# A change to a kernel

A Trainium2 kernel in raw Bass. Each change is traced through the code before it is run; then its result is given, and at the end why.

## The inputs

From the reference program:

~~~python
kernel_name = 'mk_adj_ffn_d4_adj_256_5ec9c3'
~~~

The reference program's inputs, by name, type and shape:

~~~text
x: float32 [1024, 256]
adj: int32 [1024, 1024]
L0_gnn_neigh: float32 [1024, 256]
L0_gnn_edge_emb: float32 [100000, 32]
L0_gnn_Wx1: float32 [256, 32]
L0_gnn_bx1: float32 [32]
L0_gnn_Wx2: float32 [32, 32]
L0_gnn_bx2: float32 [32]
L0_gnn_Wn1: float32 [256, 32]
L0_gnn_bn1: float32 [32]
L0_gnn_Wn2: float32 [32, 32]
L0_gnn_bn2: float32 [32]
L0_gnn_We: float32 [32, 32]
L0_gnn_be: float32 [32]
L0_gnn_Wv: float32 [256, 128]
L0_gnn_bv: float32 [128]
L0_gnn_Wfe: float32 [32, 128]
L0_gnn_bfe: float32 [128]
L0_gnn_Wfx: float32 [256, 128]
L0_gnn_bfx: float32 [128]
L0_ffn_gate_w: float32 [256, 16]
L0_ffn_gate_b: float32 [16]
L0_ffn_w1: float32 [16, 256, 512]
L0_ffn_b1: float32 [16, 512]
L0_ffn_w2: float32 [16, 512, 256]
L0_ffn_b2: float32 [16, 256]
L0_ffn_gamma: float32 [256]
L0_ffn_beta: float32 [256]
L1_gnn_W: float32 [256, 256]
L1_gnn_a_src: float32 [4, 64]
L1_gnn_a_dst: float32 [4, 64]
L1_ffn_gate_w: float32 [256, 8]
L1_ffn_gate_b: float32 [8]
L1_ffn_W1: float32 [8, 256, 512]
L1_ffn_b1: float32 [8, 512]
L1_ffn_W2: float32 [8, 512, 256]
L1_ffn_b2: float32 [8, 256]
L2_gnn_w1: float32 [256, 256]
L2_gnn_w2: float32 [256, 256]
L2_gnn_w3: float32 [256, 256]
L2_gnn_bias: float32 [256]
L2_ffn_Wr: float32 [256, 8]
L2_ffn_W1s: float32 [256, 1024]
L2_ffn_b1s: float32 [1024]
L2_ffn_W2s: float32 [1024, 256]
L2_ffn_b2s: float32 [256]
L2_ffn_W1p: float32 [8, 256, 1024]
L2_ffn_b1p: float32 [8, 1024]
L2_ffn_W2p: float32 [8, 1024, 256]
L2_ffn_b2p: float32 [8, 256]
L3_gnn_W: float32 [256, 256]
L3_gnn_a: float32 [512, 1]
L3_gnn_wtrans: float32 [512, 256]
L3_ffn_gate_w: float32 [256, 16]
L3_ffn_gate_b: float32 [16]
L3_ffn_w1: float32 [16, 256, 512]
L3_ffn_w2: float32 [16, 256, 512]
L3_ffn_w3: float32 [16, 512, 256]
~~~

## The kernel

This version passes the check below. Parts that the changes do not touch are left out, as marked.

~~~python
import concourse.bass as bass
from concourse import mybir
from contextlib import ExitStack
P = 128
N = 1024
NT = N // P
D = 256
DC = D // P
EPS = 1e-5
MASKED = -1e30
UN_NARROW, UN_WIDE = 4, 2
HEAD = 2
def build(nc, A, out):
# ... lines 14 to 25 left out
    with top:
        def keep(name, shape, dt=F32):
            return top.enter_context(nc.sbuf_tensor(name, shape, dt))
# ... lines 29 to 32 left out
        ident = keep("ident", [P, P])
# ... lines 34 to 46 left out
        more = keep("more", [1, 1], I32)
        table = keep("table", [P, 32 + UN_NARROW], U32)
        dest = keep("dest", [P, 32], U32)
        own = keep("own", [P, 32])
# ... lines 51 to 56 left out
        class Phase:
            def __init__(self, name, side="left"):
                self.name, self.side, self.ctx = name, side, ExitStack()
            def __enter__(self):
                return self
            def sb(self, name, shape, dt=F32):
                return self.ctx.enter_context(nc.sbuf_tensor(f"{self.name}_{name}", shape, dt, side=self.side))
            def ps(self, name, shape, dt=F32):
                return self.ctx.enter_context(nc.psum_tensor(f"{self.name}_{name}", shape, dt))
            def sem(self, name):
                sems.append(nc.alloc_semaphore(f"{self.name}_{name}"))
                return sems[-1]
# ... lines 69 to 116 left out
        class RowNorm:
            def __init__(self, ph, tp):
                self.tp = tp
                self.linked, self.raised = ph.sem("norm_linked"), ph.sem("norm_raised")
                self.var_ready, self.rstd_ready = ph.sem("norm_var"), ph.sem("norm_rstd")
                self.xn_ready, self.turned, self.xnT_ready = ph.sem("norm_xn"), ph.sem("norm_turned"), ph.sem("norm_xnT")
# ... lines 123 to 137 left out
            def turn(self, pe, t):
                n = len(self.tp)
                pe.wait_ge(self.xn_ready, t + 1)
                if t >= n:
                    pe.wait_ge(self.xnT_ready, t - n + 1)
                for c in range(DC):
                    ins = nc.tensor.transpose(self.tp[t % n][:, c, :], xn[:, t, c * P:(c + 1) * P], ident[:, :])
                ins.then_inc(self.turned, 1)
# ... lines 146 to 149 left out
        class Front(RowNorm):
            def __init__(self, ph, E, gw_name, gb_name, tp, psl, batches=None, raised_here=(NT - 1,)):
                super().__init__(ph, tp)
                self.raised_here, self.links = raised_here, 0
                self.batches = batches or [[t] for t in range(NT)]
                self.E, self.gw_name, self.gb_name = E, gw_name, gb_name
                self.psl = psl
                self.gw = ph.sb("front_gw", [P, DC, E])
                self.gb = ph.sb("front_gb", [P, E]) if gb_name else None
                self.loaded = ph.sem("front_loaded")
                self.summed, self.ranked, self.stored = ph.sem("front_summed"), ph.sem("front_ranked"), ph.sem("front_stored")
                self.ALL = 32 if gb_name else 16
            def load(self, sp):
                sp.dma_start(self.gw[:, :, :], A[self.gw_name].rearrange("(c p) n -> p c n", p=P)).then_inc(self.loaded, 16)
                if self.gb_name:
                    sp.dma_start(self.gb[:, :], A[self.gb_name].unsqueeze(0).to_broadcast([P, self.E]))\
                        .then_inc(self.loaded, 16)
# ... lines 167 to 222 left out
        class WeightedSum:
            def __init__(self, ph, room):
                K = 2
                self.K = K
                self.yg = [room[t % len(room)][:, t // len(room) * K * D:(t // len(room) + 1) * K * D]
                           .rearrange("p (k d) -> p k d", d=D) for t in range(NT)]
                self.loaded = [ph.sem(f"y_loaded{t}") for t in range(NT)]
                self.ready = ph.sem("sum_ready")
            def load(self, sp):
                y_v = y_rows[0:self.K * N, :].rearrange("(k t p) d -> p t k d", p=P, t=NT)
                for t in range(NT):
                    sp.dma_start(self.yg[t], y_v[:, t, :, :]).then_inc(self.loaded[t], 16)
            def add(self, dve, link, t, acc, base):
                dve.wait_ge(self.loaded[t], 16)
                link(nc.vector.scalar_tensor_tensor(out=acc, in0=self.yg[t][:, 0, :], scalar=wts[:, 0, t:t + 1],
                                                    in1=base, op0=ALU.mult, op1=ALU.add))
                nc.vector.scalar_tensor_tensor(out=acc, in0=self.yg[t][:, 1, :], scalar=wts[:, 1, t:t + 1],
                                               in1=acc, op0=ALU.mult, op1=ALU.add).then_inc(self.ready, 1)
        class LastLayer:
            base, arena = x, None
# ... lines 243 to 246 left out
            def sync(self, sp):
                o_v = out.rearrange("(t p) d -> p t d", p=P)
                for t in range(NT):
                    sp.wait_ge(self.sums.ready, t + 1)
# ... lines 251 to 264 left out
        class Handover:
            base, arena = x, None
# ... lines 267 to 272 left out
            def rows(self, dve, link):
                for t in range(NT + 1):
                    if t < NT:
                        self.sums.add(dve, link, t, x[:, t, :], x[:, t, :])
                        dve.wait_ge(self.sums.ready, t + 1)
# ... lines 278 to 283 left out
        def constants_gpsimd(pool, iota_i, iota_pi, made):
# ... lines 285 to 288 left out
            link(nc.gpsimd.affine_select(out=ident[:, :], in_=ident[:, :], compare_op=ALU.not_equal, fill=1.0,
                                         base=0, pattern=[[-1, P]], channel_multiplier=1))
            link(nc.gpsimd.memset(before_b[:, :], 1.0))
            link(nc.gpsimd.affine_select(out=before_b[:, :], in_=before_b[:, :], compare_op=ALU.is_gt, fill=0.0,
                                         base=0, pattern=[[1, P]], channel_multiplier=-1))
# ... lines 294 to 315 left out
        def attention(block, ph, heads, slope, lowest, rows, rest, values, width, finish,
# ... lines 317 to 321 left out
            pT = [ph.sb(f"pT{n}", [P, NT, P]) for n in range(2)]
            small = ph.sb("small", [P, 4, units])
            gm, bent, b1, b2 = (small[:, n, :] for n in range(4))
# ... lines 325 to 328 left out
            sloped, shifted, turned = ph.sem("sloped"), ph.sem("shifted"), ph.sem("turned")
# ... lines 330 to 335 left out
            def _(dve):
# ... lines 337 to 346 left out
                def shift(u):
                    dve.wait_ge(sloped, u + 1)
                    if u >= 2:
                        dve.wait_ge(turned, 2 * (u - 1))
# ... lines 351 to 371 left out
            def _(pool):
                link = linker(pool, pool_done)
                for u in range(units):
# ... lines 375 to 379 left out
                    nc.gpsimd.tensor_tensor(b2[:, c], b1[:, c], rest[:, c], ALU.subtract).then_inc(biased, 1)
# ... lines 381 to 385 left out
            def _(act):
# ... lines 387 to 392 left out
                def exp_of(u):
                    for hf in range(2):
                        act.wait_ge(turned, 2 * u + hf + 1)
# ... lines 396 to 418 left out
            def _(pe):
                if "tensor" in extra:
                    extra["tensor"](pe)
                def turn(u):
                    pe.wait_ge(shifted, u + 1)
                    for hf in range(2):
                        if u >= deep:
                            pe.wait_ge(exped, 2 * (u - deep) + hf + 1)
                        for c in range(hf * NT // 2, (hf + 1) * NT // 2):
                            ins = nc.tensor.transpose(tp[u % deep][:, c, :], lm[u % 2][:, c * P:(c + 1) * P],
                                                      ident[:, :])
                        ins.then_inc(turned, 1)
                def weigh(u):
                    k, part = divmod(u, group)
# ... lines 433 to 455 left out
        def attend(block, ph, front, heads, slope, lowest, rows, rest, values, width, finish, scores, done, free=0,
                   settle=None, more=(), group=1, behind=4, wait=0):
# ... lines 458 to 555 left out
        def graph0(gate_of):
            HID, OUT, ED = 32, 128, 32
            with Phase("g0") as ph:
# ... lines 559 to 564 left out
                with Phase("p0") as pp:
# ... lines 566 to 612 left out
                    def _(sp):
                        sp.dma_start(x[:, :, :], A["x"].rearrange("(t p) d -> p t d", p=P)).then_inc(x_loaded, 16)
# ... lines 615 to 619 left out
                        for t in range(NT):
                            sp.dma_start(adj[:, t, :], A["adj"][t * P:(t + 1) * P, :]).then_inc(adj_loaded[t], 16)
# ... lines 622 to 773 left out
        class BeforeGraph1(Handover):
            H, DH, SLOPE, EARLY = 4, 64, 0.2, 5
            base = xn
            def __init__(self, ph):
                H, DH = self.H, self.DH
                self.rest = ph.sb("rest", [P, NT, H])
                self.dst = ph.sb("dst", [P, H, N])
                self.V = ph.sb("V", [P, NT, H, DH + 1])
                self.w = ph.sb("w", [P, DC, D])
                self.wr = ph.sb("wr", [P, DC, D])
                self.a = ph.sb("a", [P, DC, 2])
                self.a_parted, self.parted = ph.sb("a_parted", [P, DC, 2, 2]), ph.sem("parted")
                self.wa = ph.sb("wa", [P, DC, H])
                self.wab = ph.sb("wab", [P, DC, H, P])
                self.weights_loaded, self.post_loaded = ph.sem("weights_loaded"), ph.sem("post_loaded")
                self.shifted = ph.sem("shifted")
                self.folded, self.spread = ph.sem("folded"), ph.sem("spread")
                self.columns, self.valued = ph.sem("columns"), ph.sem("valued")
                self.columns_kept, self.values_kept = ph.sem("columns_kept"), ph.sem("values_kept")
# ... lines 793 to 803 left out
            def prefetch(self, sp):
                sp.dma_start(self.w[:, :, :], A["L1_gnn_WT"].rearrange("(c p) n -> p c n", p=P)).then_inc(self.weights_loaded, 16)
                sp.dma_start(self.wr[:, :, :], A["L1_gnn_W"].rearrange("(c p) n -> p c n", p=P)).then_inc(self.weights_loaded, 16)
                sp.dma_start(self.a[:, :, :].rearrange("p c k -> p (c k)"), A["L1_gnn_aT"]).then_inc(self.weights_loaded, 16)
                for dst, name in ((self.gamma, "L0_ffn_gamma"), (self.beta, "L0_ffn_beta")):
                    sp.dma_start(dst[:, :], A[name].unsqueeze(0).to_broadcast([P, D])).then_inc(self.post_loaded, 16)
# ... lines 810 to 824 left out
            def tensor(self, pe):
# ... lines 826 to 834 left out
                pe.wait_ge(self.sums.ready, 1)
# ... lines 836 to 843 left out
            def project(self, pe, t):
                H = self.H
# ... lines 846 to 853 left out
                ins.then_inc(self.columns, 1)
# ... lines 855 to 868 left out
            def scalar(self, act):
                H, DH, SLOPE = self.H, self.DH, self.SLOPE
                nc.scalar.activation(spent[:, :], power[:, 0, :], ACT.Exp)
                def keep(t):
                    act.wait_ge(self.columns, t + 1)
                    nc.scalar.activation(self.dst[:, :, t * P:(t + 1) * P], self.pd[t % 2][:, :, :], ACT.Copy)\
                        .then_inc(self.columns_kept, 1)
                    act.wait_ge(self.valued, t + 1)
                    ins = nc.scalar.activation(self.rest[:, t, :], self.pv[t % 2][:, D:D + H], ACT.Copy, scale=1.0 - SLOPE)
                    if t < self.EARLY:
                        ins = self.keep_values(self.pv[t % 2][:, 0:D], t)
                    ins.then_inc(self.values_kept, 1)
# ... lines 881 to 885 left out
            def vector_idle(self, dve):
                H, DH = self.H, self.DH
# ... lines 888 to 890 left out
                for k in range(2):
                    part = slice(k * DH, (k + 1) * DH)
# ... lines 893 to 895 left out
            def vector(self, dve):
# ... lines 897 to 901 left out
                def summed(t):
                    z = self.z[:, t, :]
                    self.sums.add(dve, link, t, z, xn[:, t, 0:D])
                    dve.wait_ge(self.sums.ready, t + 1)
# ... lines 906 to 930 left out
        def graph1(before, gate_of):
            H, DH, SLOPE = before.H, before.DH, before.SLOPE
            rest, dst, V = before.rest, before.dst, before.V
            with Phase("g1") as ph:
                r, part = ph.sb("r", [P, NT, H, 1]), [ph.sb(f"part{n}", [P, H, DH]) for n in range(2)]
# ... lines 936 to 955 left out
                attend(block, ph, front, H, SLOPE, lambda u: False, lambda u: dst[:, u % H, :],
                          rest[:, :, :].rearrange("p t h -> p (t h)"),
                          lambda u, c: V[:, c, u % H, :], DH + 1, finish, None, lambda t: (t + 1) * H + 4,
                       more={"tensor": project, "scalar_first": place}, group=H, behind=5, wait=2)
        class BeforeGraph2(Handover):
            KINDS, AHEAD = 3, 1
            def __init__(self, ph):
                KINDS, size = self.KINDS, NT * self.KINDS * D
                self.arena = ph.sb("arena", [P, size], F32R)[:, :]
                self.high = ph.sb("high", [P, NT, KINDS, D], F32R)
                self.low = self.arena.rearrange("p (t v d) -> p t v d", t=NT, v=KINDS)
                self.w, self.bias = ph.sb("w", [P, DC, KINDS, D]), ph.sb("bias", [P, D])
                self.adjT = [ph.sb(f"adjT{n}", [P, NT, P], I32) for n in range(2)]
                self.mask = [ph.sb(f"mask{n}", [P, KINDS, NT, P], F32R) for n in range(2)]
                self.pso = [ph.ps(f"pso{n}", [P, D]) for n in range(2)]
                self.loaded, self.masked = ph.sem("loaded"), ph.sem("masked")
                self.adjT_loaded = [ph.sem(f"adjT_loaded{n}") for n in range(2)]
                self.multiplied, self.rounded, self.split = ph.sem("multiplied"), ph.sem("rounded"), ph.sem("split")
# ... lines 974 to 977 left out
            def prefetch(self, sp):
                for v in range(self.KINDS):
                    sp.dma_start(self.w[:, :, v, :], A[f"L2_gnn_w{v + 1}"].rearrange("(c p) n -> p c n", p=P))\
                        .then_inc(self.loaded, 16)
                sp.dma_start(self.bias[:, :], A["L2_gnn_bias"].unsqueeze(0).to_broadcast([P, D])).then_inc(self.loaded, 16)
# ... lines 983 to 1001 left out
            def tensor(self, pe):
                pe.wait_ge(self.loaded, 16 * (self.KINDS + 1))
# ... lines 1004 to 1025 left out
            def scalar(self, act):
                for t in range(NT + 1):
                    if t < NT:
                        self.norm.place(act, t)
                    if t >= 1:
                        act.wait_ge(self.multiplied, t)
                        pair, last = self.psh[(t - 1) % 2]
                        nc.scalar.activation(self.high[:, t - 1, 0:2, :], pair, ACT.Copy)
                        nc.scalar.activation(self.high[:, t - 1, 2:3, :], last, ACT.Copy).then_inc(self.rounded, 1)
# ... lines 1035 to 1038 left out
            def vector(self, dve):
                link = linker(dve, self.linked)
                def lower(t):
                    dve.wait_ge(self.rounded, t + 1)
                    pair, last = self.psh[t % 2]
# ... lines 1044 to 1046 left out
                for t in range(NT + 3):
                    if 1 <= t <= NT:
                        self.norm.norm(dve, t - 1)
                    if t < NT:
                        self.sums.add(dve, link, t, x[:, t, :], x[:, t, :])
                        dve.wait_ge(self.sums.ready, t + 1)
# ... lines 1053 to 1055 left out
        def graph2(before, gate_of, own_weights):
            first = before.AHEAD
            with Phase("g2") as ph:
# ... lines 1059 to 1061 left out
                masked, summed, added, biased = ph.sem("masked"), ph.sem("summed"), ph.sem("added"), ph.sem("biased")
                vd, own_loaded = ph.sem("vd"), ph.sem("own_loaded")
# ... lines 1064 to 1066 left out
                def _(sp):
                    for t in range(2, NT):
# ... lines 1069 to 1071 left out
                        if t == 3:
                            front.load(sp)
                            for buf, src in own_weights:
                                sp.dma_start(buf, src).then_inc(own_loaded, 16)
                    front.store(sp)
                @block.tensor
                def _(pe):
                    for t in range(NT):
                        if t >= 2:
                            pe.wait_ge(masked, t - 1)
                            pe.wait_ge(added, t - 1)
                        if t >= first:
                            for c in range(NT):
                                ins = before.product(t, c)
                            ins.then_inc(summed, 1)
# ... lines 1087 to 1102 left out
                def _(dve):
# ... lines 1104 to 1107 left out
                    for t in range(NT):
                        if t >= 1 and t + 1 < NT:
                            dve.wait_ge(adjT_loaded[(t + 1) % 2], 16 * ((t + 1) // 2))
                            if t > first:
                                dve.wait_ge(summed, t - first)
# ... lines 1113 to 1117 left out
                        if t >= first:
                            dve.wait_ge(summed, t + 1 - first)
                        nc.vector.tensor_tensor(x[:, t, :], x[:, t, :], before.pso[t % 2][:, :], ALU.add).then_inc(added, 1)
                        dve.wait_ge(added, t + 1)
# ... lines 1122 to 1127 left out
        class BeforeGraph3(Handover):
            EARLY = NT // 2
            def __init__(self, ph, room):
                self.V = room
                self.projected, self.placed = ph.sem("projected"), ph.sem("placed")
                self.rest = ph.sb("rest", [P, NT, 2])
                self.dst = ph.sb("dst", [P, 2, N])
                self.wt = ph.sb("wt", [P, DC, 2, D])
                self.wT = ph.sb("wT", [P, DC, D])
                self.a = ph.sb("a", [P, 2, DC])
                self.wa = ph.sb("wa", [P, DC, 2])
                self.wab = ph.sb("wab", [P, DC, P])
                self.weights_loaded, self.wt_loaded = ph.sem("weights_loaded"), ph.sem("wt_loaded")
                self.folded, self.spread = ph.sem("folded"), ph.sem("spread")
                self.columns, self.owns, self.kept = ph.sem("columns"), ph.sem("owns"), ph.sem("dst_kept")
# ... lines 1143 to 1148 left out
            def prefetch(self, sp):
                sp.dma_start(self.wT[:, :, :], A["L3_gnn_WT"].rearrange("(f p) d -> p f d", p=P)).then_inc(self.weights_loaded, 16)
                sp.dma_start(self.a[:, :, :].rearrange("p k f -> p (k f)"), A["L3_gnn_aT"]).then_inc(self.weights_loaded, 16)
# ... lines 1152 to 1156 left out
            def tensor(self, pe):
# ... lines 1158 to 1166 left out
                for t in range(NT + 1):
                    if t < NT:
                        self.norm.turn(pe, t)
                    if t >= 1:
# ... lines 1171 to 1175 left out
                        if t % (NT // 2) == 0:
                            ins.then_inc(self.columns, 1)
# ... lines 1178 to 1210 left out
            def keep(self, act, hf):
                act.wait_ge(self.columns, hf + 1)
                ps, q = self.half(hf)
                nc.scalar.activation(self.dst[:, 0, q], ps, ACT.Copy).then_inc(self.kept, 1)
            def vector(self, dve):
# ... lines 1216 to 1225 left out
                for hf in range(2):
                    dve.wait_ge(self.kept, hf + 1)
# ... lines 1228 to 1233 left out
        def graph3(before, gate_of):
            SLOPE = 0.2
            rest, dst, V = before.rest, before.dst, before.V
            with Phase("g3") as ph:
# ... lines 1238 to 1282 left out
                attend(block, ph, front, 2, SLOPE, lambda u: u % 2 == 1, lambda u: dst[:, u % 2, :],
# ... lines 1284 to 1286 left out
                       more={"tensor": project, "scalar_early": place, "scalar_step": scalar_step,
                             "scalar_end": lambda act: exp_step(NT - 1, act), "vector_step": vector_step,
                             "vector_end": lambda dve, link: elu(NT - 1, dve, link)})
        def gate(ph, L, E, all_probs, un, function, spare, room, dense):
# ... lines 1291 to 1295 left out
            both = ph.sb("both", [P, NT + 1, E], BF16)
            filled, tiles = ph.sb("filled", [P, E], U32), ph.sb("tiles", [P, E], U32)
            base = ph.sb("base", [P, E])
# ... lines 1299 to 1326 left out
            tiles_known, rows_known, turns_known = ph.sem("tiles_known"), ph.sem("rows_known"), ph.sem("turns_known")
# ... lines 1328 to 1356 left out
            def scalar_column(act):
                act.wait_ge(on_tiles, 1)
                nc.scalar.activation(token[:, :, 1, :], on_tile[:, :, :], ACT.Copy, scale=iota_p[:, :]).then_inc(weighted, 1)
                nc.scalar.activation(spent[:, :], power[:, 0, :], function)
            links = []
            def vector_onehots(dve):
# ... lines 1363 to 1372 left out
            def vector_slots(dve):
# ... lines 1374 to 1383 left out
                nc.vector.tensor_scalar(more[:, :], turns[0:1, :], float(-HEAD), None, ALU.add).then_inc(turns_known, 1)
# ... lines 1385 to 1395 left out
            def vector_tiles(dve):
# ... lines 1397 to 1402 left out
            def vector_columns(dve):
                link = links[0]
# ... lines 1405 to 1415 left out
            def vector_rows(dve):
                link = links[0]
# ... lines 1418 to 1421 left out
                nc.vector.tensor_scalar(table[:, 0:R], row[:, :], N - 1, None, ALU.bitwise_and).then_inc(rows_known, 1)
            def vector_experts(dve):
                link = links[0]
                link(nc.vector.tensor_reduce(et[:, :], past[:, :, :], AX.X, ALU.add))
                nc.vector.tensor_scalar(etab[0:1, 0:R], et[:, :], float(E - 1), None, ALU.min).then_inc(tiles_known, 1)
            def vector_dest(dve):
                link = linker(dve, ph.sem("dest_linked"))
                link(nc.vector.scalar_tensor_tensor(out=none[:, :], in0=row[:, :], scalar=0.0, in1=own[:, 0:R],
# ... lines 1430 to 1435 stand in the diff
                else:
                    link(nc.vector.tensor_scalar(den[:, 1, :], den[:, 0, :], 1.0, None, ALU.add))
                link(nc.vector.reciprocal(wts[:, 0, :], den[:, 1, :]))
                link(nc.vector.tensor_tensor(wts[:, 1, :], den[:, 0, :], wts[:, 0, :], ALU.mult))
                if dense:
                    for k in range(2):
                        ins = nc.vector.tensor_tensor(nth[:, k, :, :], oh[:, k, :, :], bc(wts[:, k, :].unsqueeze(2), [P, NT, E]),
                                                      ALU.mult)
                    link(ins)
# ... lines 1445 to 1451 stand in the diff
                self.E, self.name, self.pT = E, name, pT
                self.rows, self.turned_rows = ph.sb("dense", [P, NT, E]), ph.sb("denseT", [E, N])
                self.b2 = ph.sb("b2", [E, D])
                self.ready, self.turned, self.kept = ph.sem("dense_ready"), ph.sem("dense_turned"), ph.sem("dense_kept")
                self.loaded, self.summed, self.added = ph.sem("b2_loaded"), ph.sem("bias_summed"), ph.sem("bias_added")
            def load(self, sp):
                sp.dma_start(self.b2[:, :], A[self.name][0:self.E, :]).then_inc(self.loaded, 16)
            def turn(self, pe, n):
                if n >= 2:
                    pe.wait_ge(self.kept, n - 1)
                for part in range(DC):
                    ins = nc.tensor.transpose(self.pT[n % 2][0:self.E, part, :], self.rows[:, n * DC + part, :], ident[:, :])
                ins.then_inc(self.turned, 1)
            def keep(self, act):
                for n in range(NT // DC):
                    act.wait_ge(self.turned, n + 1)
                    nc.scalar.activation(self.turned_rows[:, n * DC * P:(n + 1) * DC * P].rearrange("e (c q) -> e c q", c=DC),
                                         self.pT[n % 2][0:self.E, :, :], ACT.Copy).then_inc(self.kept, 1)
            def sum(self, pe):
                pe.wait_ge(self.loaded, 16)
                pe.wait_ge(self.kept, NT // DC)
                for t in range(NT):
                    if t >= 2:
                        pe.wait_ge(self.added, t - 1)
                    nc.tensor.matmul(self.pT[t % 2][:, :, :].rearrange("p c q -> p (c q)"), self.turned_rows[:, t * P:(t + 1) * P],
                                     self.b2[:, :], start=True, stop=True).then_inc(self.summed, 1)
                pe.wait_ge(self.added, NT)
            def add(self, dve, target):
                for t in range(NT):
# ... lines 1481 to 1486 stand in the diff
                self.h_hi, self.h_lo, self.w2_hi, self.w2_lo, self.ys = h_hi, h_lo, w2_hi, w2_lo, ys
                self.loaded = loaded
                self.risen, self.ready, self.rounded = ph.sem("own_risen"), ph.sem("own_ready"), ph.sem("own_rounded")
                self.split, self.fallen, self.kept = ph.sem("own_split"), ph.sem("own_fallen"), ph.sem("own_kept")
                self.w_rounded, self.w_split = ph.sem("own_w_rounded"), ph.sem("own_w_split")
            def rise(self, pe, k):
                F = self.FC * P
                if k == 0:
                    pe.wait_ge(self.loaded, 48)
                if k >= 2:
                    pe.wait_ge(self.ready, k - 1)
                for f in range(self.FC):
                    for c in range(DC):
                        ins = nc.tensor.matmul(self.pH[k % 2][:, f, :], w1_own[:, c * F + f * P:c * F + (f + 1) * P],
                                               xnT[:, c, k * P:(k + 1) * P], start=(c == 0), stop=(c == DC - 1))
                ins.then_inc(self.risen, 1)
            def fall(self, pe, k):
                pe.wait_ge(self.w_split, 1)
                pe.wait_ge(self.split, k + 1)
                if k >= 2:
                    pe.wait_ge(self.kept, k - 1)
                m = k % 2
                for f in range(self.FC):
                    for n, (h, w) in enumerate(((self.h_hi, self.w2_hi), (self.h_hi, self.w2_lo), (self.h_lo, self.w2_hi))):
                        ins = nc.tensor.matmul(self.pY[m][:, :], h[m][:, f, :], w[:, f * D:(f + 1) * D],
                                               start=(f == 0 and n == 0), stop=(f == self.FC - 1 and n == 2))
                ins.then_inc(self.fallen, 1)
            def clear(self, pe, b):
                if b == 1:
                    pe.wait_ge(self.ready, NT)
            def round_weights(self, act):
                act.wait_ge(self.loaded, 48)
                nc.scalar.activation(self.w2_hi[:, :], w2_own[:, :], ACT.Copy).then_inc(self.w_rounded, 1)
            def activate(self, act, k):
# ... lines 1521 to 1528 left out
                ins.then_inc(self.ready, 1)
                act.wait_ge(self.ready, k + 1)
                nc.scalar.activation(self.h_hi[m][:, :, :], self.hT[m], ACT.Copy).then_inc(self.rounded, 1)
# ... lines 1532 to 1540 left out
            def end(self, dve, k):
                m = k % 2
                dve.wait_ge(self.fallen, k + 1)
                nc.vector.tensor_tensor(self.ys[m][:, :], self.pY[m][:, :], b2_own[:, :], ALU.add).then_inc(self.kept, 1)
                dve.wait_ge(self.kept, k + 1)
                nc.vector.tensor_tensor(x[:, k, :], x[:, k, :], self.ys[m][:, :], ALU.add)
        def experts(L, E, F, kind, all_probs, own_loaded, w1_name, w2_name, b2_name, after):
            UN = un = UN_WIDE if own_loaded else UN_NARROW
            T = loop_tiles(E, UN)
            FC = F // P
            up = 2 if kind == "silu" else 1
            function = {"relu": ACT.Relu, "gelu": ACT.Gelu, "silu": ACT.Silu}[kind]
            W1C = up * DC * F + (0 if kind == "silu" else FC)
            LEAST = 2 * N // P // UN
            LAG = UN + (2 if own_loaded else 1)
            with Phase(f"r{L}") as pr, Phase(f"e{L}") as ph:
                pT = [pr.ps(f"pT{n}", [P, DC, P]) for n in range(2)]
# ... lines 1558 to 1566 stand in the diff
                ys = [ph.sb(f"ys{n}", [P, D]) for n in range(UN)]
                idx = [ph.sb(f"idx{n}", [P, 1], U32) for n in range(UN)]
                if after.arena is None:
                    h_hi, h_lo = ([ph.sb(f"{k}{n}", [P, FC, P], F32R) for n in range(2)] for k in ("h_hi", "h_lo"))
                    w2_hi, w2_lo = ([ph.sb(f"{k}{n}", [P, FC * D], F32R) for n in range(2)] for k in ("w2_hi", "w2_lo"))
                else:
                    W2C, HC = FC * D, FC * P
                    w2_hi, w2_lo = ([after.arena[:, n * W2C:(n + 1) * W2C] for n in (2 * k, 2 * k + 1)] for k in range(2))
                    h_hi, h_lo = ([after.arena[:, 4 * W2C + n * HC:4 * W2C + (n + 1) * HC].rearrange("p (f q) -> p f q", q=P)
# ... lines 1576 to 1578 left out
                if own_loaded:
# ... lines 1580 to 1590 left out
                turned, xsT_ready = ph.sem("turned"), ph.sem("xsT_ready")
# ... lines 1592 to 1594 left out
                after.attach(ph, sums, pT, pY, pH)
                block = ph.block()
                w1_v, w2_v = A[w1_name], A[w2_name]
                def loop(eng, step):
                    eng.wait_ge(turns_known, 1)
                    further = eng.value_load(more[0:1, 0:1], min_val=LEAST - HEAD, max_val=T // UN - HEAD)
# ... lines 1601 to 1608 left out
                own = OwnTiles(ph, FC, function, pH, pY, hT, h_hi, h_lo, w2_hi[1], w2_lo[1], ys, own_loaded) if own_loaded else None
                def before(i, b, by):
                    return i + (b - by) // UN, (b - by) % UN
                def early(i, b, n):
                    return isinstance(i, int) and UN * i + b < n
                @block.sync
# ... lines 1615 to 1626 stand in the diff
                    def step(i, b):
                        t = UN * i + b
                        e = sp.value_load(etab[0:1, bass.ds(t, 1)], min_val=0, max_val=E - 1)
                        if early(i, b, UN):
                            sp.wait_ge(w1_loaded[b], 16)
# ... lines 1632 to 1647 left out
                    sums.load(sp)
                    after.sync(sp)
                @block.gpsimd
                def _(pool):
# ... lines 1652 to 1658 left out
                    def load(i, b):
                        t = UN * i + b
                        if not early(i, b, UN):
                            pool.wait_ge(turned, t - UN + 1)
                        pool.wait_ge(idx_ready, t + 1)
                        pool.nop(nofuse=True)
                        pool.indirect_dma_start(out=xs[b][:, :], out_offset=None, in_=xn_rows[:, :],
                                                in_offset=bass.IndirectOffsetOnAxis(ap=idx[b][:, :], axis=0))\
                            .then_inc(xs_loaded[b], 16)
                    def step(i, b):
                        load(i, b)
# ... lines 1670 to 1676 left out
                    after.gpsimd(pool)
                @block.tensor
                def _(pe):
                    def turn(i, b):
                        t = UN * i + b
                        pe.wait_ge(xs_loaded[b], 16 * (i + 1))
                        if not early(i, b, 2):
                            pe.wait_ge(xsT_ready, t - 1)
                        for c in range(DC):
                            ins = nc.tensor.transpose(pT[b % 2][:, c, :], xs[b][:, c * P:(c + 1) * P], ident[:, :])
                        ins.then_inc(turned, 1)
                    def rise(i, b):
                        t = UN * i + b
                        pe.wait_ge(w1_loaded[b], 16 * (i + 2))
# ... lines 1691 to 1696 stand in the diff
                                ins = nc.tensor.matmul(pH[b % 2][:, f, :], w1[b][:, at:at + P], xsT[b % 2][:, c, :],
                                                       start=(c == 0), stop=(c == DC - 1))
                        ins.then_inc(h_summed, 1)
                    def fall(i, b):
                        t = UN * i + b
                        pe.wait_ge(w2_split, t + 1)
                        pe.wait_ge(h_split, t + 1)
                        if own and early(i, b, UN):
                            pe.wait_ge(own.kept, NT - 1 + b)
# ... lines 1706 to 1708 left out
                        for f in range(FC):
                            for n, (h, w) in enumerate(((h_hi, w2_hi), (h_hi, w2_lo), (h_lo, w2_hi))):
                                ins = nc.tensor.matmul(pY[m][:, :], h[m][:, f, :], w[m][:, f * D:(f + 1) * D],
                                                       start=(f == 0 and n == 0), stop=(f == FC - 1 and n == 2))
                        ins.then_inc(y_summed, 1)
                    def step(i, b):
                        second = early(i, b, 2) and not early(i, b, 1) and not own
                        if second:
                            rise(*before(i, b, 1))
                        turn(i, b)
                        if own and early(i, b, UN):
                            own.clear(pe, b)
                        if not early(i, b, 1) and not second:
                            rise(*before(i, b, 1))
                        if own and early(i, b, 2) and b == 1:
                            own.fall(pe, NT - 1)
# ... lines 1725 to 1727 left out
                    if own:
                        for k in range(NT):
                            own.rise(pe, k)
                            if k == 0:
                                ranks(pe)
                            if k > 0:
                                own.fall(pe, k - 1)
                            if k == 4:
                                table_of_pairs(pe)
# ... lines 1737 to 1756 stand in the diff
                    def step(i, b):
                        t = UN * i + b
                        act.wait_ge(w2_loaded[b], 16 * (i + 2))
                        if own and early(i, b, UN):
                            act.wait_ge(own.fallen, NT - 1 + b)
                            act.wait_ge(own.split, NT - 1 + b)
                        if not early(i, b, 2):
                            act.wait_ge(y_summed, t - 1)
                        nc.scalar.activation(w2_hi[b % 2][:, :], w2[b][:, :], ACT.Copy).then_inc(w2_rounded, 1)
                        act.wait_ge(h_summed, t + 1)
                        if kind == "silu":
                            if not early(i, b, 2):
                                act.wait_ge(h_ready, t - 1)
                            nc.scalar.activation(sg[b % 2][:, :, :], pH[b % 2][:, 0:FC, :], function)\
                                .then_inc(h_gated, 1)
                        else:
                            if not early(i, b, 2):
                                act.wait_ge(h_split, t - 1)
                            for f in range(FC):
                                b1 = w1[b][:, DC * F + f:DC * F + f + 1]
                                ins = nc.scalar.activation(hT[b % 2][:, f, :], pH[b % 2][:, f, :],
                                                           function, bias=b1)
                            ins.then_inc(h_ready, 1)
                        act.wait_ge(h_ready, t + 1)
                        nc.scalar.activation(h_hi[b % 2][:, :, :], hT[b % 2], ACT.Copy).then_inc(h_rounded, 1)
                    exps, slots, column = gate_scalar
                    exps(act)
                    if own:
                        own.round_weights(act)
                        for k in range(NT):
                            own.activate(act, k)
                            if k == 1:
                                slots(act)
                            if k == 2:
                                column(act)
# ... lines 1792 to 1799 stand in the diff
                def _(dve):
                    def copy(i, b):
                        t = UN * i + b
                        dve.wait_ge(turned, t + 1)
                        if not early(i, b, 2):
                            dve.wait_ge(h_summed, t - 1)
                        nc.vector.tensor_copy(xsT[b % 2][:, :, :], pT[b % 2][:, :, :]).then_inc(xsT_ready, 1)
# ... lines 1807 to 1809 left out
                    def product(i, b):
# ... lines 1811 to 1814 left out
                        nc.vector.tensor_tensor(hT[b % 2], sg[b % 2][:, :, :], pH[b % 2][:, FC:2 * FC, :],
# ... lines 1816 to 1824 left out
                    def end(i, b):
# ... lines 1826 to 1830 left out
                        nc.vector.tensor_copy(ys[b][:, :], pY[b % 2][:, :]).then_inc(y_ready, 1)
                    def step(i, b):
# ... lines 1833 to 1838 left out
                        if own and early(i, b, 2) and b == 1:
                            own.end(dve, NT - 1)
                        if not early(i, b, 2):
                            end(*before(i, b, 2))
                    def first_rows(dve):
# ... lines 1844 to 1862 stand in the diff
                        product(last, UN - 1)
# ... lines 1864 to 1871 stand in the diff
            experts(L, E, F, kind, all_probs, own_loaded, f"w1_{L}", f"w2_{L}", f"b2_{L}" if b2 else None, after)
        def layer_end():
            nc.clear_and_free_semaphores(sems)
            sems.clear()
# ... lines 1876 to 1884 left out
        ffn(1, 8, 512, "gelu", before2, all_probs=True)
        layer_end()
        with Phase("own") as po:
# ... lines 1888 to 1890 left out
            own_weights = [(w1_own[:, :], A["w1_2"][8, :, :]), (w2_own[:, :], A["w2_2"][8, :, :]),
                           (b2_own[:, :], A["b2_2"][8, :].unsqueeze(0).to_broadcast([P, D]))]
            own_loaded = graph2(before2, (8, "L2_ffn_Wr", None), own_weights)
# ... lines 1894 to 1901 left out
def _arrays(inputs):
# ... lines 1903 to 1905 left out
    def rows(w):
# ... lines 1907 to 1932 left out
def kernel(**inputs):
# ... lines 1934 to 1938 left out
    A = {n: nc.dram_tensor(n + "_in", v.shape, mybir.dt.from_np(v.dtype), kind="ExternalInput").ap()
# ... lines 1940 to 1944 left out
~~~

## The check

Each version is built for the chip and then run in the instruction-level simulator with its race detector on. The run must end, and the outputs must be finite and agree with the reference within bounds. A version can fail by a data race, a semaphore race, a deadlock, NaN or inf, wrong values, a read of memory that it has not written, or a refusal by the build. The simulator fills memory that was never written with NaN and refuses most reads of bytes that still belong to an earlier tile.

## Change 1, to the kernel above

~~~diff
--- before.py
+++ after.py
@@ -1430,6 +1430,8 @@
                                                     op0=ALU.is_equal, op1=ALU.mult))
                 nc.vector.scalar_tensor_tensor(out=dest[:, 0:R], in0=row[:, :], scalar=-float(CODE * P), in1=none[:, :],
                                                op0=ALU.add, op1=ALU.add)
+            def vector_weights(dve):
+                link = links[0]
                 dve.wait_ge(exped, 1)
                 if all_probs:
                     link(nc.vector.tensor_reduce(den[:, 1, :], ez[:, :, :], AX.X, ALU.add))
@@ -1445,7 +1447,8 @@
                     nc.vector.tensor_tensor(dense.rows[:, :, :], nth[:, 0, :, :], nth[:, 1, :, :], ALU.add)\
                         .then_inc(dense.ready, 1)
             return ((tensor_ranks, tensor_table), (scalar_exps, scalar_slots, scalar_column),
-                    (vector_onehots, vector_slots, vector_tiles, vector_columns, vector_rows, vector_experts, vector_dest),
+                    (vector_onehots, vector_slots, vector_tiles, vector_columns, vector_weights, vector_rows, vector_experts,
+                     vector_dest),
                     tiles_known, rows_known, turns_known)
         class SecondBiases:
             def __init__(self, ph, E, name, pT):
@@ -1481,6 +1484,50 @@
                     dve.wait_ge(self.summed, t + 1)
                     nc.vector.tensor_tensor(target[:, t, 0:D], target[:, t, 0:D],
                                             self.pT[t % 2][:, :, :].rearrange("p c q -> p (c q)"), ALU.add).then_inc(self.added, 1)
+        class GapBiases:
+            def __init__(self, ph, E, name, pT, pY, pH):
+                self.E, self.name = E, name
+                self.pT = [t[:, :, :].rearrange("p c q -> p (c q)") for t in pT] + [t[:, :] for t in pY]
+                self.pS = [h[:, :, :].rearrange("p f q -> p (f q)").rearrange("p (t d) -> p t d", d=D) for h in pH]
+                self.rows, self.turned_rows = ph.sb("dense", [P, NT, E]), ph.sb("denseT", [E, N])
+                self.b2 = ph.sb("b2", [E, D])
+                self.ready, self.turned, self.kept = ph.sem("dense_ready"), ph.sem("dense_turned"), ph.sem("dense_kept")
+                self.loaded, self.summed, self.added = ph.sem("b2_loaded"), ph.sem("bias_summed"), ph.sem("bias_added")
+                self.tiles_over = ph.sem("tiles_over")
+            def load(self, sp):
+                sp.dma_start(self.b2[:, :], A[self.name][0:self.E, :]).then_inc(self.loaded, 16)
+            def turn(self, pe):
+                pe.wait_ge(self.ready, 1)
+                for n in range(NT // DC):
+                    for part in range(DC):
+                        ins = nc.tensor.transpose(self.pT[n][0:self.E, part * P:(part + 1) * P], self.rows[:, n * DC + part, :],
+                                                  ident[:, :])
+                    ins.then_inc(self.turned, 1)
+            def keep(self, act):
+                for n in range(NT // DC):
+                    act.wait_ge(self.turned, n + 1)
+                    nc.scalar.activation(self.turned_rows[:, n * DC * P:(n + 1) * DC * P], self.pT[n][0:self.E, :], ACT.Copy)\
+                        .then_inc(self.kept, 1)
+            def sum(self, pe, rows_known):
+                pe.wait_ge(self.loaded, 16)
+                for pair in range(NT // 2):
+                    pe.wait_ge(self.kept, pair + 1 if pair < NT // 2 - 1 else NT // DC)
+                    if pair == 1:
+                        pe.wait_ge(rows_known, 1)
+                    if pair >= 2:
+                        pe.wait_ge(self.added, pair - 1)
+                    for t in (2 * pair, 2 * pair + 1):
+                        ins = nc.tensor.matmul(self.pS[pair % 2][:, t % 2, :], self.turned_rows[:, t * P:(t + 1) * P],
+                                               self.b2[:, :], start=True, stop=True)
+                    ins.then_inc(self.summed, 1)
+            def clear(self, pe, b):
+                pe.wait_ge(self.added, NT // 2 - 1 + b)
+            def add(self, dve, target):
+                for pair in range(NT // 2):
+                    dve.wait_ge(self.summed, pair + 1)
+                    two = slice(2 * pair, 2 * pair + 2)
+                    nc.vector.tensor_tensor(target[:, two, 0:D], target[:, two, 0:D], self.pS[pair % 2][:, :, :], ALU.add)\
+                        .then_inc(self.added, 1)
         class OwnTiles:
             def __init__(self, ph, FC, function, pH, pY, hT, h_hi, h_lo, w2_hi, w2_lo, ys, loaded):
                 self.FC, self.function, self.pH, self.pY, self.hT = FC, function, pH, pY, hT
@@ -1558,9 +1605,10 @@
                 pY = [pr.ps(f"pY{n}", [P, D]) for n in range(2)]
                 pH = [pr.ps(f"pH{n}", [P, up * FC, P]) for n in range(2)]
                 room = [h[:, :, :].rearrange("p f q -> p (f q)") for h in (pT if own_loaded else pH)]
-                biases = SecondBiases(pr, E, b2_name, pT) if b2_name else None
+                gap = b2_name and not own_loaded
+                biases = GapBiases(pr, E, b2_name, pT, pY, pH) if gap else SecondBiases(pr, E, b2_name, pT) if b2_name else None
                 gate_tensor, gate_scalar, gate_vector, tiles_known, rows_known, turns_known = \
-                    gate(pr, L, E, all_probs, un, function, None if own_loaded else pY[1][:, 0:P], room, biases)
+                    gate(pr, L, E, all_probs, un, function, None if own_loaded or gap else pY[1][:, 0:P], room, biases)
                 w1 = [ph.sb(f"w1{n}", [P, W1C]) for n in range(UN)]
                 w2 = [ph.sb(f"w2{n}", [P, FC * D]) for n in range(UN)]
                 xs = [ph.sb(f"xs{n}", [P, D]) for n in range(UN)]
@@ -1615,12 +1663,14 @@
                 def _(sp):
                     def guess(b):
                         return b * E // UN
+                    if gap:
+                        biases.load(sp)
                     for b in range(UN):
                         if kind == "silu" and b == UN - 1:
                             sp.wait_ge(xs_loaded[0], 16)
                         sp.dma_start(w1[b][:, :], w1_v[guess(b), :, :]).then_inc(w1_loaded[b], 16)
                         sp.dma_start(w2[b][:, :], w2_v[guess(b), :, :]).then_inc(w2_loaded[b], 16)
-                    if biases:
+                    if biases and not gap:
                         biases.load(sp)
                     after.prefetch(sp)
                     sp.wait_ge(tiles_known, 1)
@@ -1691,6 +1741,8 @@
                         pe.wait_ge(xsT_ready, t + 1)
                         if not early(i, b, 2):
                             pe.wait_ge(h_ready, t - 1)
+                        elif gap:
+                            biases.clear(pe, b)
                         for f in range(up * FC):
                             for c in range(DC):
                                 at = (f // FC * DC + c) * F + f % FC * P
@@ -1737,20 +1789,25 @@
                     else:
                         ranks(pe)
                         table_of_pairs(pe)
+                        if gap:
+                            biases.turn(pe)
+                            biases.sum(pe, rows_known)
                     last = loop(pe, step)
-                    if biases:
+                    if own:
                         pe.wait_ge(biases.ready, 1)
                         biases.turn(pe, 0)
                     rise(last, UN - 1)
-                    if biases:
+                    if own:
                         biases.turn(pe, 1)
                     fall(last, UN - 2)
-                    if biases:
+                    if own:
                         biases.turn(pe, 2)
                     fall(last, UN - 1)
-                    if biases:
+                    if own:
                         biases.turn(pe, 3)
                         biases.sum(pe)
+                    if gap:
+                        pe.wait_ge(biases.tiles_over, 1)
                     after.tensor(pe)
                 @block.scalar
                 def _(act):
@@ -1792,8 +1849,10 @@
                     else:
                         slots(act)
                         column(act)
+                        if gap:
+                            biases.keep(act)
                     loop(act, step)
-                    if biases:
+                    if own:
                         biases.keep(act)
                     after.scalar(act)
                 @block.vector
@@ -1844,19 +1903,21 @@
                         dve.wait_ge(rows_known, 1)
                         for b in range(UN):
                             next_rows(b, b)
-                    onehots, slots, tiles, columns, rows, experts_known, destinations = gate_vector
+                    onehots, slots, tiles, columns, weights, rows, experts_known, destinations = gate_vector
                     onehots(dve)
                     if own:
                         for k in range(NT):
                             for part in {0: [slots, own.split_weights], 1: [tiles], 2: [columns, experts_known],
-                                         5: [rows, first_rows, destinations]}.get(k, []):
+                                         5: [rows, first_rows, destinations, weights]}.get(k, []):
                                 part(dve)
                             own.split_hidden(dve, k)
                             if k > 0:
                                 own.end(dve, k - 1)
                     else:
-                        for part in (slots, tiles, columns, rows, first_rows, experts_known, destinations):
+                        for part in (slots, tiles, columns, weights, rows, first_rows, experts_known, destinations):
                             part(dve)
+                        if biases:
+                            biases.add(dve, after.base)
                     last = loop(dve, step)
                     split_w2(last, UN - 1)
                     if kind == "silu":
@@ -1864,8 +1925,10 @@
                     split_h(last, UN - 1)
                     end(last, UN - 2)
                     end(last, UN - 1)
+                    if gap:
+                        nc.vector.memset(more[:, :], 0).then_inc(biases.tiles_over, 1)
                     after.vector_idle(dve)
-                    if biases:
+                    if own:
                         biases.add(dve, after.base)
                     after.vector(dve)
         def ffn(L, E, F, kind, after, b2=True, all_probs=False, own_loaded=None):
~~~

### Trace

1. Hunks in order.
   - `vector_dest` is split. The softmax-weight part becomes `vector_weights`, on `links[0]` in place of `dest_linked`. It touches `den`, `wts`, `nth`, `oh`, `dense.rows`, `dense.ready`.
   - The returned tuple gains `vector_weights` after `vector_columns`.
   - New class `GapBiases`: transposes into pT[0], pT[1], pY[0], pY[1], products into pH[0], pH[1], sems `turned`, `kept`, `summed`, `added`, `tiles_over`.
   - `experts` sets `gap`, chooses the class, and passes spare `None` for gap.
   - Sync: `biases.load` comes first for gap.
   - Tensor: `rise` gains `biases.clear`; turn and sum move before the loop; the tail interleave is kept for `own`; a `tiles_over` wait is added.
   - Scalar: `keep` moves before the loop for gap.
   - Vector: parts are reordered, `add` moves before the loop, and a memset of `more` increments `tiles_over`.

2. Shapes. Layer 1 is `ffn(1, 8, 512, "gelu", ...)`: FC = 4, up = 1, so pH[n] is [128, 4, 128], 512 fp32, 2 KiB, one bank. `pS` views it as [128, 2, 256], and `t % 2` in {0, 1} fits. pT[n] and pY[n] both flatten to 256 columns; `part * P:(part + 1) * P` gives 0:128 and 128:256. `pT` holds four entries and NT // DC = 4, so n = 0..3 is in range. Layer 0's F is in left-out lines; the view needs FC = 4 there too if that layer has b2.

3. Transposes and keeps. `turn` waits `ready` 1, then writes n = 0, 1, 2, 3 to four different tiles, with no reuse and so no `kept` wait inside. `keep(n)` waits `turned` n + 1 and writes columns 256n to 256n + 255 of `turned_rows`. `sum` pair p uses tiles 2p and 2p + 1, the same columns, after `kept` p + 1: pair 0 needs 1, pair 2 needs 3, pair 3 needs NT // DC = 4. The reads match their writers.

4. Banks in `sum`. Pairs 0 and 2 use pH[0], pairs 1 and 3 pH[1]. Pair 2 waits `added` 1 and pair 3 waits `added` 2, so each overwrite follows the DVE read of the same tile. Both matmuls of a pair have start=True in one bank. The Trainium skill's PSUM page says such a start clears written-bits over the whole bank but not data. Each product is a single matmul with nothing accumulating later, so the first half keeps its value.

5. Do the first loop tiles collide with this work? `turn(0,0)` and `turn(0,1)` write pT, and PE has already waited `kept` 4, so ACT's reads of pT and pY are over. `rise(0,0)` writes pH[0] after `clear(pe, 0)`: `added` >= 4 - 1 + 0 = 3, meaning pairs 0, 1, 2 are done. `rise(0,1)` waits 4, covering pair 3 in pH[1]. Later rises have `h_ready`. Both `rise` calls come with integer i, since `before(0, 1, 1)` is (0, 0) and `before(0, 2, 1)` is (0, 1), so `early(i, b, 2)` is true and the clear does run.

6. The gate's use of pH as `room`. Pair 0 overwrites pH[0] before `rows_known`. Could a gate reader still be on it? DVE reads in slots, tiles and columns precede `vector_weights` on its FIFO, and `ready` is raised by that part's last instruction. ACT reads in `slots` and `column` precede `keep`, and PE waits `kept` 1. Only the reader in `vector_rows` comes later; `pe.wait_ge(rows_known, 1)` guards pH[1] but not pH[0]. Which half holds the table product is in left-out lines, so no fault can be shown. The spare becoming `None` is likewise decided inside `gate`, which already accepts `None` for the own layer.

7. `vector_weights` before `vector_rows`. It waits `exped`, and ACT runs `exps` before slots and column, so no cycle arises. It uses `links[0]`, the linker the earlier `vector_columns` also takes. It overwrites `nth` when dense. Does anything later still need the old `nth`? The printed lines of rows, experts and dest read `row`, `past`, `et`, `own` and `none`; the opening lines of `vector_rows` are left out. In the own layer weights run directly after destinations, the former order.

8. Deadlock trace for gap.
   - DVE: onehots, slots, tiles, columns, weights, rows, first_rows, experts, destinations, add, loop.
   - PE: ranks, table, turn, sum, loop.
   - ACT: exps, slots, column, keep, loop.
   PE's `ready` comes from weights, which needs only earlier PE and ACT work. DVE rows needs the table, issued on PE ahead of `turn`. PE pair 1 needs `rows_known`, which DVE raises before `add`. DVE `add` pair 0 needs `summed` 1, then PE pair 2 proceeds on `added` 1. `b2` is the first SP load, so `loaded` 16 arrives. Every wait has an earlier issuer.

9. The moved addition writes `after.base` before the loop: xn for `BeforeGraph1`, x for `BeforeGraph2`. Expert inputs are gathered from `xn_rows` in DRAM, so values do not change from altered xn. Could the store from xn to `xn_rows` still be reading? `experts` receives no `stored` semaphore, yet its gathers need those rows complete; that suggests the graph block waits for the store, though the waiting line itself is left out. On the far side, `sums.add` reads base. PE waited `added` 4 before `rise(0,1)`, and DVE later waits that tile's `h_summed`, so the write is ordered before the read by a semaphore path and not by queue order alone.

10. Removed waits. PE formerly ended on `added` NT before `after.tensor`, which covered DVE's last pY reads. Its replacement is `pe.wait_ge(biases.tiles_over, 1)`. The memset follows both `end` calls on DVE, and VectorE is a strict FIFO whose next operation starts after the pipe has drained, so the increment implies the copies finished. ACT loses its tail `keep` waits. `BeforeGraph1.scalar` then runs an Exp on `spent` and waits `columns`, which only PE past `tiles_over` raises. `BeforeGraph2.scalar` waits `multiplied` before writing `high`; `norm.place` is not printed.

11. The memset target `more` is read by `value_load` on each looping engine. `loop` prints that load at its head, ahead of the steps. DVE's last `end` needs PE's `y_summed`, which needs the SP weight loads (`w1_loaded` at 16 * (i + 2)), the pool gathers (`xs_loaded`) and ACT's rounded operands, all issued after those loads. The zero therefore lands after every reader. An int32 memset in SBUF is legal on VectorE.

12. Own and no-bias layers. With own, `if own:` keeps the same sequence as `if biases:`, and `b2_2` exists. Without b2, `gap` is falsy, `biases` is None, and `if biases:` in the vector branch skips the add. Space barely moves: `dense`, `denseT` and `b2` have the shapes they had in `SecondBiases`, and one semaphore is added.

13. Weighing. No printed line shows a fault. The riskiest new access is the early product into the pH banks shared with the gate and the first rises. It is closed by `kept`, `rows_known` and `pe.wait_ge(self.added, NT // 2 - 1 + b)`. What remains open is which pH half the gate's table uses, what a `None` spare selects, and whether the xn store is drained; a fault there would most likely be a data race. The forecast is a pass.

Verdict before the run: it passes the check (chance of passing: 80 in 100).

### Result

The version passed the check. It also gave the right result on a Trainium2 chip.

## Why change 1 passed

A near version failed with a data race:

~~~text
PsumBankConflict: PSUM bank conflict (core 0): PE WRITE(r1_pY0) and the earlier DVE READ(r1_pY0) both use PSUM bank 4, partitions 0-31, and nothing orders them: the earlier instruction is DVE instruction #805 and engine PE is only synchronized with DVE instructions through #803.
Prior Instruction I-7177 : DVE TensorCopy out=[dt.float32@e1_ys2_set:[[256, 128], [1, 256]]] in=[dt.float32@r1_pY0_set:[[256, 128], [1, 256]]]  update:S[e1_y_ready]++1
[cut]
~~~

From that version to this one:

~~~diff
--- before.py
+++ after.py
@@ -1494,4 +1494,5 @@
                 self.ready, self.turned, self.kept = ph.sem("dense_ready"), ph.sem("dense_turned"), ph.sem("dense_kept")
                 self.loaded, self.summed, self.added = ph.sem("b2_loaded"), ph.sem("bias_summed"), ph.sem("bias_added")
+                self.tiles_over = ph.sem("tiles_over")
             def load(self, sp):
                 sp.dma_start(self.b2[:, :], A[self.name][0:self.E, :]).then_inc(self.loaded, 16)
@@ -1806,4 +1807,6 @@
                         biases.turn(pe, 3)
                         biases.sum(pe)
+                    if gap:
+                        pe.wait_ge(biases.tiles_over, 1)
                     after.tensor(pe)
                 @block.scalar
@@ -1923,4 +1926,6 @@
                     end(last, UN - 2)
                     end(last, UN - 1)
+                    if gap:
+                        nc.vector.memset(more[:, :], 0).then_inc(biases.tiles_over, 1)
                     after.vector_idle(dve)
                     if own:
~~~

The bias work moved off the tail is where it could most easily have broken. In the old kernel PE ended `biases.sum` with `pe.wait_ge(self.added, NT)`. DVE raised `added` only after `end(last, UN - 2)` and `end(last, UN - 1)`, so that wait also covered the last copies out of `pY`. Moving the bias ahead of the loop takes it away.

The near version lacked a replacement. Its message names DVE #805, a TensorCopy from `r1_pY0` into `e1_ys2`. With `UN_NARROW` = 4, `UN - 2` = 2 and 2 % 2 = 0, so this fits `end(last, UN - 2)`. PE knew DVE only through #803. The PE write is not named by line; it is likely the next user of `pY`, handed over by `after.attach(ph, sums, pT, pY, pH)` and started in `after.tensor(pe)`.

Here `nc.vector.memset(more[:, :], 0).then_inc(biases.tiles_over, 1)` follows both `end` calls, and PE waits on it before `after.tensor(pe)`. The deciding rule comes from the message: a PE write must be synchronized past the last DVE read of that bank. That an increment on a later DVE compute instruction covers earlier ones is how the checker counts; the Trainium skill's PSUM page gives VectorE a strict FIFO queue and engine-attached increments at completion. The chip run was also right.

The trace in hindsight. Step 10 decided it: it found the lost `added` NT wait and its replacement `tiles_over`. One phrase there is false: "whose next operation starts after the pipe has drained". The Trainium skill's VectorE page says an instruction that is not held starts earlier, and that the drain is no visibility fence. The order rests on FIFO issue and on the increment coming at the later instruction's completion.

Step 13 ranked the `pH` reuse as riskiest, while the near version failed on `pY`.

Steps 6, 7, 9 and 10 rested partly on left-out lines: the gate's table half, the start of `vector_rows`, the xn store, `norm.place`. The pass settles these doubts as far as the check and the one chip run reach.

To carry over. When work at the tail of a loop is moved ahead of it, list the waits that leave with it, and check that the next engine to write those PSUM banks still waits past the last evacuating copy.
